# A change to a kernel

A Trainium2 kernel in Tile. Each change is traced through the code before it is run; then its result is given, and at the end why.

## The inputs

From the reference program:

~~~python
kernel_name = 'mk_sandwich_d1_jaxref_r8_0d89ff'
~~~

The reference program's inputs, by name, type and shape:

~~~text
L0_attn_x: float32 [16, 256, 128]
L0_attn_w_qkv: float32 [128, 384]
L0_attn_w_out: float32 [128, 128]
L0_attn_b_out: float32 [128]
L0_ffn_ln1_w: float32 [2, 128]
L0_ffn_ln1_b: float32 [2, 128]
L0_ffn_ln2_w: float32 [2, 128]
L0_ffn_ln2_b: float32 [2, 128]
L0_ffn_wq: float32 [2, 128, 128]
L0_ffn_wk: float32 [2, 128, 128]
L0_ffn_wv: float32 [2, 128, 128]
L0_ffn_wo: float32 [2, 128, 128]
L0_ffn_bq: float32 [2, 128]
L0_ffn_bk: float32 [2, 128]
L0_ffn_bv: float32 [2, 128]
L0_ffn_bo: float32 [2, 128]
L0_ffn_gate_w: float32 [2, 128, 8]
L0_ffn_gate_b: float32 [2, 8]
L0_ffn_e_w1: float32 [2, 8, 128, 512]
L0_ffn_e_b1: float32 [2, 8, 512]
L0_ffn_e_w2: float32 [2, 8, 512, 128]
L0_ffn_e_b2: float32 [2, 8, 128]
~~~

## The kernel

This version passes the check below. Parts that the changes do not touch are left out, as marked.

~~~python
import math
from contextlib import ExitStack
import concourse.bass as bass
import concourse.tile as tile
from concourse import mybir
from concourse.masks import make_identity
from concourse._compat import with_exitstack
F32 = mybir.dt.float32
F32R = mybir.dt.float32r
BF16 = mybir.dt.bfloat16
I32 = mybir.dt.int32
AF = mybir.ActivationFunctionType
ALU = mybir.AluOpType
AX = mybir.AxisListType
PSUM = bass.MemoryType.PSUM
B, T, D = 16, 256, 128
H, HD = 16, 8
L, E, DFF = 2, 8, 512
P = 128
NF = DFF // P
EPS = 1e-5
SCALE = 1.0 / math.sqrt(HD)
NEG = -(2.0 ** 100)
# ... lines 24 to 39 stand in the diff
    tc: tile.TileContext,
    x: bass.AP,
    vecs: bass.AP,
    rows: bass.AP,
# ... lines 44 to 55 stand in the diff
    nc = tc.nc
    const = ctx.enter_context(tc.tile_pool(name="const", bufs=1))
    work = ctx.enter_context(tc.tile_pool(name="work", bufs=2))
    small = ctx.enter_context(tc.tile_pool(name="small", bufs=4))
    ps_s = ctx.enter_context(tc.tile_pool(name="ps_s", bufs=1, space=PSUM))
    ps_a = ctx.enter_context(tc.tile_pool(name="ps_a", bufs=1, space=PSUM))
    ps_m = ctx.enter_context(tc.tile_pool(name="ps_m", bufs=2, space=PSUM))
    dram = ctx.enter_context(tc.tile_pool(name="dram", bufs=1, space=bass.MemoryType.DRAM))
    z = [const.tile([P, 2, D], F32, name=f"z_{b}") for b in range(B)]
    hT2 = [const.tile([P, 2 * T], F32, name=f"hT2_{g}") for g in range(B // 2)]
# ... lines 66 to 77 stand in the diff
    row = const.tile([P, NROW], F32, name="row")
    nc.scalar.dma_start(wqk_sb[:, 0], wqk[0])
    nc.scalar.dma_start(vec, vecs)
    nc.scalar.dma_start(wvo_sb[:, 0], wvo[0])
    nc.sync.dma_start(row, rows.partition_broadcast(P))
    for a in range(1, 3):
        nc.scalar.dma_start(wqk_sb[:, a], wqk[a])
# ... lines 85 to 92 stand in the diff
    nc.vector.memset(pick, 0.0)
    for a in range(2):
        h = slice(64 * a, 64 * a + 64)
        for u in range(2):
# ... lines 97 to 105 stand in the diff
            out=mask_q[:, c], in_=mask_q[:, c], compare_op=ALU.is_ge, fill=NEG, base=0,
            pattern=[[-1, P]], channel_multiplier=1,
        )
    mask_h = const.tile([P, 4, 64], BF16, name="mask_h")
    for a in range(2):
        h = slice(64 * a, 64 * a + 64)
        nc.gpsimd.tensor_copy(mask_h[h], mask_q[h, :, h])
    NQ = 4
    qk_rows = [const.tile([P, NJ, 2, T], F32R, name=f"qk_rows_{i}") for i in range(NQ)]
    minus = work.tile([2, NJ * T], F32, tag="hl", name="minus", bufs=1)
    nc.vector.memset(minus, -1.0)
    cuts_sb = work.tile([2, 2, T], F32, tag="pT", name="cuts_sb", bufs=4)
    nc.sync.dma_start(cuts_sb, cuts)
    for i in range(NQ):
        nc.vector.memset(qk_rows[i][:, 0:4].bitcast(F32), 0.0)
        nc.gpsimd.memset(qk_rows[i][:, 4:8].bitcast(F32), 0.0)
        for r in range(2):
            o = 64 * r + ROWMAX
            nc.sync.dma_start(
                qk_rows[i][o : o + 2, :, 1].bitcast(F32), minus.rearrange("p (j t) -> p j t", j=NJ)
            )
            o = 64 * r + ROWCUT
            nc.sync.dma_start(
                qk_rows[i][o : o + 9 : 8].rearrange("p j w t -> p j (w t)").bitcast(F32),
                cuts_sb.rearrange("p w t -> p (w t)").unsqueeze(1).to_broadcast([2, NJ, 2 * T]),
            )
    NV = 2
    va = [const.tile([P, 4, H, 32], F32, name=f"va_{i}") for i in range(NV)]
    for v in va:
        nc.gpsimd.memset(v, 0.0)
        for r in range(2):
            nc.gpsimd.memset(v[:, :, 8 * r : 8 * r + 8, 16 * r + 1 : 16 * r + 2], 1.0)
    def stats(mv, src, tag):
        for i in range(mv.shape[1]):
            st = small.tile([P, 6], F32, tag="st", name=f"st_{tag}_{i}")
            nc.vector.bn_stats(st, src[:, i])
            nc.vector.bn_aggr(mv[:, i], st)
    def rsqrt_of(mv, tag):
        n = mv.shape[1]
        rs = small.tile([P, n], F32, tag=f"rs{n}", name=f"rs_{tag}")
        nc.gpsimd.tensor_scalar(rs, mv[:, :, 1], EPS, None, ALU.add)
        nc.gpsimd.tensor_tensor(rs, rs, nhalf[:, 0:n], ALU.pow)
        return rs
    def shift_of(mv, rs, tag):
        n = mv.shape[1]
        sh = small.tile([P, n], F32, tag=f"sh{n}", name=f"sh_{tag}")
        nc.vector.scalar_tensor_tensor(sh, mv[:, :, 0], -1.0, rs, ALU.mult, ALU.mult)
        return sh
    def scaled(dst, src, rs, sh):
        for i in range(src.shape[1]):
            nc.scalar.activation(
                dst[:, i], src[:, i], AF.Identity, bias=sh[:, i : i + 1], scale=rs[:, i : i + 1]
            )
    def normalized(dst, src, tag):
        mv = moments(src.shape[1], tag)
        stats(mv, src, tag)
        rs = rsqrt_of(mv, tag)
        for i in range(src.shape[1]):
            nc.vector.tensor_scalar(
                dst[:, i], src[:, i], mv[:, i, 0:1], rs[:, i : i + 1], ALU.subtract, ALU.mult
            )
    def moments(n, tag):
        return small.tile([P, n, 2], F32, tag=f"mv{n}", name=f"mv_{tag}")
    def transposed(srcs, tag):
        pt = ps_m.tile([P, 4, P], F32, tag="m", name=f"pt_{tag}")
        for i, src in enumerate(srcs):
            nc.tensor.transpose(pt[:, i], src, ident)
        return pt[:, 0 : len(srcs)].rearrange("p i t -> p (i t)")
    TILES = [(None, 0), (0, 0), (0, 2), (None, 4), (0, 4), (0, 6)]
    def scores_max(n, i, mx, tag):
        u, j0 = TILES[n]
        nj = 4 if u is None else 2
        q, k = qk_rows[i % NQ][:, :, 0], qk_rows[i % NQ][:, :, 1]
        sc = ps_s.tile([P, NA, 512], F32, tag="s1", name=f"s1_{tag}")
        s = sc.rearrange("p a (j k) -> p a j k", j=nj)
        for c in range(2):
            for a in range(NA):
                h = slice(64 * a, 64 * a + 64)
                o = 64 * c if u is None else P + 64 * c
                nc.tensor.matmul(
                    s[:, a, :, o : o + 64], pick[h, c], mask_h[h, 0:nj],
                    start=(c == 0), stop=False, skip_group_check=True,
                )
        for j in range(nj):
            for a in range(NA):
                rows_a = slice(64 * a, 64 * a + ROWMAX)
                qs = q[rows_a, j0 + j, 0:P] if u is None else q[rows_a, j0 + j, P:]
                ks = k[rows_a, j0 + j, 0:P] if u is None else k[rows_a, j0 + j]
                nc.tensor.matmul(
                    s[:, a, j], qs, ks, start=False, stop=(j == nj - 1), skip_group_check=True
                )
        nc.vector.tensor_reduce(
            mx[:, 0 if u is None else 1, :, j0 : j0 + nj], s, AX.X, ALU.max
        )
    def scores_exp(n, i, tag):
# ... lines 201 to 203 left out
        sc = ps_s.tile([P, NA, 512], F32, tag="s2", name=f"s2_{tag}")
        s = sc.rearrange("p a (j q) -> p a j q", j=nj)
        for j in range(nj):
            for a in range(NA):
                rows_a = slice(64 * a, 64 * a + ROWMAX + 2)
                ks = k[rows_a, j0 + j, P:] if u is None else k[rows_a, j0 + j, 0:P]
                qs = q[rows_a, j0 + j, P:] if u is None else q[rows_a, j0 + j]
                nc.tensor.matmul(
                    s[:, a, j], ks, qs, start=(j == 0), stop=(j == nj - 1), skip_group_check=True
                )
        pT = work.tile([P, NA, 512], F32, tag="pT", name=f"pT_{tag}", bufs=4)
        nc.scalar.activation(pT, sc, AF.Exp, scale=SCALE)
        p = pT.rearrange("p a (j q) -> p a j q", j=nj)
        for a in range(NA):
            diag = p[:, a, :, 0:P]
            nc.gpsimd.affine_select(
                out=diag, in_=diag, compare_op=ALU.is_ge, fill=0.0, base=0,
                pattern=[[0, nj], [1, P]], channel_multiplier=-1,
            )
        return p
    def weighted(n, b, p, av, first):
# ... lines 225 to 228 left out
        for j in range(nj):
            for a in range(NA):
# ... lines 231 to 233 left out
                nc.tensor.matmul(
                    o[:, P:] if u is None else o, v[:, i, 8 * par + 4 * a + jj % 4], p[:, a, j],
                    start=(c not in first), stop=False, skip_group_check=True,
                )
                first.add(c)
    NT = len(TILES)
    EARLY, MAIN, LATE = 0, 1, 2
    class Plan:
        def __init__(self):
            self.steps = []
        def put(self, slot, fn, phase=LATE):
            self.steps.append((slot, phase, len(self.steps), fn))
        def emit(self):
            with tc.manual_schedule():
                for _, _, _, fn in sorted(self.steps, key=lambda s: s[:3]):
                    fn()
    def plan_norm(plan, slots, src, dst, tag):
        st = {}
        def first():
            st["mv"] = moments(2, tag)
            stats(st["mv"], src(), tag)
        def second():
            st["rs"] = rsqrt_of(st["mv"], tag)
        def third():
            sh = shift_of(st["mv"], st["rs"], tag)
            scaled(dst(), src(), st["rs"], sh)
        plan.put(slots[0], first)
        plan.put(slots[1], second, EARLY)
        plan.put(slots[2], third)
    def plan_pair(plan, i, a, sources, applied, hT_of, done=None):
        s0, g = NT * i, i // 2
        st = {}
        def normed(k):
            if k == 0:
                st["xn"] = work.tile([P, 4, D], F32, tag="xn", name=f"xn_{i}", bufs=1)
            return st["xn"][:, 2 * k : 2 * k + 2]
        def transpose():
            st["pt"] = transposed([st["xn"][:, k] for k in range(4)], f"i{i}")
        def to_hT():
            st["hT"] = work.tile([P, 2 * T], F32, tag="hT", name=f"hT_{i}")
            hT_of(st["hT"], st["pt"])
        def project(w):
            if w == 1:
                st["hl"] = work.tile([P, 4, 2, T], F32, tag="hl", name=f"hl_{i}", bufs=1)
            st["pp"] = ps_m.tile([P, 2, T], F32, tag="p", name=f"pp_{i}_{w}", bufs=1)
            nc.tensor.matmul(st["pp"], wqk_sb[:, a, w], st["hT"], start=True, stop=True)
        def bias(w):
            c = (C_BQ, C_BK)[w] + a
            return vec[:, c : c + 1]
        def high(w):
            nc.scalar.activation(
                st["hl"][:, 2 * w].bitcast(F32R), st["pp"], AF.Identity, bias=bias(w)
            )
        def low(w):
            nc.vector.scalar_tensor_tensor(
                st["hl"][:, 2 * w + 1], st["pp"], bias(w), st["hl"][:, 2 * w],
                ALU.add, ALU.subtract,
            )
        def place(k):
            for n in range(4):
                q, kk = n // 2, 2 + n % 2
                nc.sync.dma_start(
                    qk_rows[(i + k) % NQ][n : P : 8].bitcast(F32),
                    st["hl"][:, q : kk + 1 : kk - q, k],
                )
        def values():
            st["pv"] = ps_m.tile([P, 4, D], F32, tag="m", name=f"pv_{i}")
            for k in range(4):
                nc.tensor.matmul(
                    st["pv"][:, k], st["hT"][:, k * P : (k + 1) * P], wvo_sb[:, a, 0],
# ... lines 304 to 312 left out
        for k in range(2):
            slot = s0 - 34 + 6 * k
            plan_norm(
                plan, (slot, slot + 1, slot + 1), lambda k=k: sources(k), lambda k=k: normed(k),
                f"i{i}_{k}",
            )
            if applied:
                plan.put(s0 - 19 + 6 * k, lambda k=k: applied(k))
        plan.put(s0 - 24, transpose)
        plan.put(s0 - 24, to_hT)
        plan.put(s0 - 22, lambda: project(1))
        plan.put(s0 - 20, lambda: high(1))
        plan.put(s0 - 19, lambda: low(1))
        plan.put(s0 - 18, lambda: project(0))
        plan.put(s0 - 18, lambda: high(0))
        plan.put(s0 - 15, lambda: low(0))
        plan.put(s0 - 15, lambda: place(0))
        plan.put(s0 - 11, lambda: place(1))
        plan.put(s0 - 2, values)
        plan.put(s0 - 1, to_va)
    def plan_sequence(plan, i, a, b, tag, after):
        s0 = NT * i
        st = {}
        first = set()
        def maximum(n):
            if n == 0:
                st["mx"] = small.tile([P, 2, NA, NJ], F32, tag="mx", name=f"mx_{tag}")
            scores_max(n, i, st["mx"], f"{tag}_{n}")
        def transpose_max():
            st["pm"] = ps_m.tile([P, 512], F32, tag="m", name=f"pm_{tag}")
            for u in range(2):
                nc.tensor.transpose(
                    st["pm"][0:H, u * P : (u + 1) * P],
                    st["mx"][:, u].rearrange("p a j -> p (a j)"), ident,
                )
        def high_max():
            st["hi"] = work.tile([H, T], F32R, tag="mhi", name=f"mhi_{tag}")
            nc.scalar.activation(st["hi"], st["pm"][0:H, 0:T], AF.Identity)
        def low_max():
            lo = work.tile([H, T], F32, tag="mlo", name=f"mlo_{tag}")
            hi = st["hi"].bitcast(F32)
            nc.vector.tensor_tensor(lo, st["pm"][0:H, 0:T], hi, ALU.subtract)
            for n, src in enumerate((hi, lo)):
                nc.sync.dma_start(
                    qk_rows[i % NQ][ROWMAX + n : P : 64, :, 0].bitcast(F32), src
                )
        def exps(n):
            if n == 0:
                st["av"] = ps_a.tile([P, 2, T], F32, tag="a", name=f"av_{tag}")
            st["p", n] = scores_exp(n, i, f"{tag}_{n}")
        def evict():
            st["at"] = work.tile([P, 2, T], F32, tag="at", name=f"at_{tag}")
            nc.scalar.copy(st["at"], st["av"])
        def compact():
            st["y"] = work.tile([P, T], F32, tag="y", name=f"y_{tag}")
            st["sums"] = work.tile([P, 32], F32, tag="sums", name=f"sums_{tag}")
            nc.sync.dma_start(st["sums"], st["at"][1:P:16])
            nc.sync.dma_start(st["y"], st["at"][0:P:2])
        def inverse():
            inv = dram.tile([8, 2 * T], F32, tag="inv", name=f"inv_{tag}", bufs=2)
            nc.vector.reciprocal(st["sums"], st["sums"])
            nc.sync.dma_start(inv.rearrange("r (c k) -> (r c) k", k=32), st["sums"])
            st["inv"] = inv
        def spread():
            st["r"] = work.tile([P, T], F32, tag="r", name=f"r_{tag}")
            for t in range(2):
                nc.sync.dma_start(
                    st["r"][t:P:2],
                    st["inv"][:, t * T : (t + 1) * T].unsqueeze(1).to_broadcast([8, HD, T]),
                )
        def divide():
            nc.gpsimd.tensor_tensor(st["y"], st["y"], st["r"], ALU.mult)
        def project_out():
            po = ps_m.tile([P, 512], F32, tag="m", name=f"po_{tag}")
            for k in range(2):
                nc.tensor.matmul(
                    po[:, k * D : (k + 1) * D], st["y"][:, k * P : (k + 1) * P], wvo_sb[:, a, 1],
                    start=True, stop=True,
                )
            st["po"] = po[:, 0 : 2 * D].rearrange("p (k d) -> p k d", k=2)
        def products(n):
            for k in (n, n + 1):
                weighted(k, b, st["p", k], st["av"], first)
        for n in range(NT):
            plan.put(s0 - 10 + n, lambda n=n: maximum(n), MAIN)
            plan.put(s0 + n, lambda n=n: exps(n), MAIN)
        for n in range(0, NT, 2):
            plan.put(s0 + n + 3, lambda n=n: products(n))
        plan.put(s0 - 4, transpose_max)
        plan.put(s0 - 4, high_max)
        plan.put(s0 - 3, low_max)
        plan.put(s0 + 8, evict)
        plan.put(s0 + 8, compact)
        plan.put(s0 + 10, inverse)
        plan.put(s0 + 12, spread)
# ... lines 408 to 463 stand in the diff
            def bias():
                st["x"] = load_x(b, "xr", 2)
                st["ao"] = work.tile([P, 2, D], F32, tag="ao", name=f"ao_{b}")
                bo = row[:, R_BOUT : R_BOUT + D].unsqueeze(1).to_broadcast([P, 2, D])
                nc.vector.tensor_tensor(st["ao"], po(), bo, ALU.add)
            def an():
                st["an"] = work.tile([P, 2, D], F32, tag="an", name=f"an_{b}")
                return st["an"]
            def residual():
                nc.gpsimd.tensor_tensor(st["an"], st["x"], st["an"], ALU.add)
                nc.sync.dma_start(x1_dram[b], st["an"])
            plan.put(s, bias)
            plan_norm(plan, (s + 1, s + 3, s + 3), lambda: st["ao"], an, f"a{b}")
            plan.put(s + 7, residual)
            plan_norm(plan, (s + 9, s + 12, s + 12), lambda: st["an"], lambda: z[b], f"z{b}")
        for g in range(B // 2):
            def source(k, g=g):
                return x0[2 * g + k]
            plan_pair(plan, 2 * g, 0, source, None, lambda dst, pt: nc.scalar.copy(dst, pt))
# ... lines 483 to 489 stand in the diff
        bv = work.tile([P, P], F32, tag="bv", name=f"bv_{l}")
        nc.vector.tensor_scalar(bv, ones, vec[:, C_BV + l : C_BV + l + 1], None, ALU.mult)
        pb = ps_m.tile([P, 512], F32, tag="m", name=f"pbv_{l}")
        nc.tensor.matmul(pb[:, 0:D], bv, wvo_sb[:, 1 + l, 1], start=True, stop=True)
        bo = const.tile([P, D], F32, name=f"bo_{l}")
        o = R_BO + l * D
        nc.vector.tensor_tensor(bo, pb[:, 0:D], row[:, o : o + D], ALU.add)
        def to_hT(dst, pt):
            nc.scalar.activation(
                dst, pt, AF.Identity,
                bias=vec[:, C_LN1B + l : C_LN1B + l + 1], scale=vec[:, C_LN1W + l : C_LN1W + l + 1],
            )
        def after(plan, s, b, po):
            st = {}
            g, k = divmod(b, 2)
            h = hT2[g][:, k * T : (k + 1) * T]
# ... lines 506 to 512 stand in the diff
            def affine():
                nc.scalar.activation(
                    h, st["pt"], AF.Identity,
                    bias=vec[:, C_LN2B + l : C_LN2B + l + 1],
                    scale=vec[:, C_LN2W + l : C_LN2W + l + 1], accum_out=hs[:, b : b + 1],
                )
            plan.put(s, residual)
            plan_norm(plan, (s + 1, s + 3, s + 3), lambda: z[b], zn, f"c{l}_{b}")
            plan.put(s + 4, transpose)
            plan.put(s + 5, affine)
            finish(plan, s + 8, b, h)
        for g in range(B // 2):
            def source(k, g=g):
                return z[2 * g + k]
# ... lines 527 to 535 stand in the diff
            st["pg"] = ps_m.tile([P, 512], F32, tag="m", name=f"pg0_{b}")
            for k in range(2):
                nc.tensor.matmul(
                    st["pg"][:, k * E : (k + 1) * E], h[:, k * P : (k + 1) * P], gw_sb[:, 0],
                    start=True, stop=True,
                )
        def logits():
            gb = row[:, R_GB : R_GB + E].unsqueeze(1).to_broadcast([P, 2, E])
            nc.vector.tensor_tensor(
                lg_tok[:, 2 * b : 2 * b + 2],
                st["pg"][:, 0 : 2 * E].rearrange("p (k e) -> p k e", k=2), gb, ALU.add,
# ... lines 547 to 597 stand in the diff
            st["hb"] = work.tile([P, P], F32, tag="hb", name=f"hb_{b}")
            nc.gpsimd.tensor_scalar(st["hb"], ones, hs[:, b : b + 1], 1.0 / T, ALU.mult, ALU.mult)
        def gate():
            st["pg"] = ps_m.tile([P, 512], F32, tag="m", name=f"pg1_{b}")
            nc.tensor.matmul(st["pg"][:, 0:E], st["hb"], gw_sb[:, 1], start=True, stop=True)
        def logits():
            nc.vector.tensor_tensor(
                lg_seq[:, b], st["pg"][:, 0:E], row[:, R_GB + E : R_GB + 2 * E], ALU.add
            )
        plan.put(s - 2, spread)
        plan.put(s, gate)
        plan.put(s + 1, logits)
# ... lines 610 to 650 stand in the diff
def kernel(**inputs):
    import numpy as np
    import concourse.bacc as bacc
    from concourse.bass_utils import run_bass_kernel_spmd
    a = {k.removeprefix("L0_"): np.asarray(v) for k, v in inputs.items()}
    def ffn(name):
        return a[f"ffn_{name}"]
    w_qkv = a["attn_w_qkv"]
    wq = np.stack([w_qkv[:, 0:D], *ffn("wq")])
    wk = np.stack([w_qkv[:, D : 2 * D], *ffn("wk")])
    wv = np.stack([w_qkv[:, 2 * D :], *ffn("wv")])
    wo = np.stack([a["attn_w_out"], *ffn("wo")])
    qk_order = np.arange(D).reshape(NA, NJ, HD).transpose(0, 2, 1).ravel()
    v_order = np.arange(D).reshape(NA, 2, 4, HD).transpose(1, 0, 2, 3).ravel()
    o_order = np.arange(D).reshape(NA, 2, 2, 2, HD).transpose(0, 3, 1, 4, 2).ravel()
    zero = np.zeros((1, D), np.float32)
    bq = np.concatenate([zero, ffn("bq")])[:, qk_order]
    bk = np.concatenate([zero, ffn("bk")])[:, qk_order]
# ... lines 669 to 682 stand in the diff
        "x": a["attn_x"],
        "vecs": vecs,
        "rows": rows,
# ... lines 686 to 697 stand in the diff
    ins, args = {}, []
    for name, v in arrays.items():
        v = np.ascontiguousarray(v)
        ins[f"in_{name}"] = v
        args.append(
            nc.dram_tensor(f"in_{name}", v.shape, mybir.dt.from_np(v.dtype), kind="ExternalInput").ap()
        )
    args.append(nc.dram_tensor("out_0", (B, T, D), F32, kind="ExternalOutput").ap())
    with tile.TileContext(nc) as tc:
        sandwich_kernel(tc, *args)
    res = run_bass_kernel_spmd(nc, [ins], core_ids=[0])
    return res.results[0]["out_0"]
~~~

## The check

Each version is built for the chip and then run in the instruction-level simulator with its race detector on. The run must end, and the outputs must be finite and agree with the reference within bounds. A version can fail by a data race, a semaphore race, a deadlock, NaN or inf, wrong values, a read of memory that it has not written, or a refusal by the build. The simulator fills memory that was never written with NaN and refuses most reads of bytes that still belong to an earlier tile. Tile gives a tile its slot at its first write; tiles of one tag take their slots in the order in which the code first writes them, while other ready work may be reordered; a deadlock over slots is found when the kernel is built.

## Change 1, to the kernel above

~~~diff
--- before.py
+++ after.py
@@ -24,16 +24,25 @@
 BIG = 3.0e38
 NA, NJ = 2, 8
 ROWMAX, ROWCUT = 60, 4
+TR = 256
+NB = B * T // TR
+NTILE = 2 * B * T // TR + E - 1
 C_LN1W, C_LN1B, C_LN2W, C_LN2B = 0, L, 2 * L, 3 * L
 C_BQ = 4 * L
 C_BK = C_BQ + 1 + L
 C_BV = C_BK + 1 + L
-C_B1 = C_BV + L
-NVEC = C_B1 + E * NF
+NVEC = C_BV + L
 R_BOUT, R_BO = 0, D
 R_GB = R_BO + L * D
 R_IOTA = R_GB + L * E
-NROW = R_IOTA + E
+R_BASE = R_IOTA + E
+R_STEP = R_BASE + E
+R_LESS = R_STEP + NB
+R_TILE = R_LESS + E * E
+NROW = R_TILE + NTILE
+W_2, W_B1 = DFF, 2 * DFF
+W_B2 = W_B1 + NF
+NW = W_B2 + D
 @with_exitstack
 def sandwich_kernel(
     ctx: ExitStack,
@@ -44,12 +53,8 @@
     wqk: bass.AP,
     wvo: bass.AP,
     gw: bass.AP,
-    b2: bass.AP,
-    w1_tok: bass.AP,
-    w2_tok: bass.AP,
-    w1_seq: bass.AP,
-    w2_seq: bass.AP,
-    b1_seq: bass.AP,
+    w_tok: bass.AP,
+    w_seq: bass.AP,
     cuts: bass.AP,
     out: bass.AP,
 ):
@@ -66,12 +71,17 @@
     lg_tok = const.tile([P, 2 * B, E], F32, name="lg_tok")
     lg_seq = const.tile([P, B, E], F32, name="lg_seq")
     hs = const.tile([P, B], F32, name="hs")
+    oh_tok = const.tile([P, 2, 2 * B, E], F32, name="oh_tok")
+    w_tok2 = const.tile([P, 2 * B, 2], F32, name="w_tok2")
+    at_tok = const.tile([P, 2 * B, 2], F32, name="at_tok")
+    x_rows = dram.tile([E * NB * TR, D], F32, name="x_rows")
+    y_rows = dram.tile([NTILE * TR, D], F32, name="y_rows")
     x1_dram = [dram.tile([P, 2, D], F32, name=f"x1_{b}") for b in range(B)]
     def load_x(b, tag, bufs):
         t = work.tile([P, 2, D], F32, tag=tag, name=f"{tag}_{b}", bufs=bufs)
         nc.sync.dma_start(t, x[b].rearrange("(i p) d -> p i d", p=P))
         return t
-    x0 = {b: load_x(b, "x0", 5) for b in range(4)}
+    x0 = {b: load_x(b, "x0", 6) for b in range(4)}
     wqk_sb = const.tile([P, 3, 2, P], F32, name="wqk_sb")
     wvo_sb = const.tile([P, 3, 2, D], F32, name="wvo_sb")
     vec = const.tile([P, NVEC], F32, name="vec")
@@ -85,8 +95,6 @@
         nc.scalar.dma_start(wvo_sb[:, a], wvo[a])
     gw_sb = const.tile([P, L, E], F32, name="gw_sb")
     nc.scalar.dma_start(gw_sb, gw)
-    b2_sb = const.tile([E, L, D], F32, name="b2_sb")
-    nc.scalar.dma_start(b2_sb, b2)
     ident = const.tile([P, P], F32, name="ident")
     make_identity(nc, ident)
     pick = const.tile([P, 2, P], BF16, name="pick")
@@ -97,9 +105,16 @@
             nc.vector.tensor_copy(pick[h, u, 64 * u : 64 * u + 64], ident[h, h])
     ones = const.tile([P, P], F32, name="ones")
     nc.gpsimd.memset(ones, 1.0)
+    before = const.tile([P, P], F32, name="before")
+    nc.gpsimd.affine_select(
+        out=before, in_=ones, compare_op=ALU.is_gt, fill=0.0, base=0, pattern=[[1, P]],
+        channel_multiplier=-1,
+    )
+    zeros = work.tile([P, 8 * D], F32, tag="w", name="zeros", bufs=3)
+    nc.gpsimd.memset(zeros, 0.0)
     nhalf = const.tile([P, 4], F32, name="nhalf")
     nc.gpsimd.memset(nhalf, -0.5)
-    mask_q = const.tile([P, 4, P], BF16, name="mask_q")
+    mask_q = work.tile([P, 4, P], BF16, tag="an", name="mask_q")
     nc.gpsimd.memset(mask_q, 0.0)
     for c in range(4):
         nc.gpsimd.affine_select(
@@ -408,56 +423,41 @@
         plan.put(s0 + 14, divide)
         plan.put(s0 + 16, project_out)
         after(plan, s0 + 16, b, lambda: st["po"])
-    def top2(lg, n, tag):
+    def top2(lg, oh, w, pos, tag):
+        n = lg.shape[1]
         io = row[:, R_IOTA : R_IOTA + E].unsqueeze(1).to_broadcast([P, n, E])
-        def stile(w, name):
-            return small.tile([P, n, w], F32, tag=f"{name}_{n}", name=f"{name}_{tag}", bufs=1)
-        rows_of = work.tile([P, 4, n, E], F32, tag="hl", name=f"top_{tag}", bufs=1)
-        tmp, rest = rows_of[:, 2], rows_of[:, 3]
-        oh, mxs, pos = [], [], stile(2, "pos")
-        src = lg
-        for k in range(2):
-            mk = stile(1, f"mk{k}")
+        st = {}
+        def stile(k, name, width=1):
+            st[name, k] = small.tile(
+                [P, n, width], F32, tag=f"{name}{k}_{n}", name=f"{name}{k}_{tag}", bufs=1
+            )
+            return st[name, k]
+        def largest(k):
+            src = st["rest", 0] if k else lg
+            mk, tmp = stile(k, "mk"), stile(k, "tmp", E)
             nc.vector.tensor_reduce(mk, src, AX.X, ALU.max)
             nc.vector.tensor_tensor(tmp, src, mk.to_broadcast([P, n, E]), ALU.is_equal)
             nc.vector.tensor_tensor(tmp, tmp, io, ALU.mult)
-            nc.vector.tensor_reduce(pos[:, :, k : k + 1], tmp, AX.X, ALU.min)
-            o = rows_of[:, k]
+        def place(k):
+            nc.vector.tensor_reduce(pos[:, :, k : k + 1], st["tmp", k], AX.X, ALU.min)
             nc.vector.tensor_tensor(
-                o, io, pos[:, :, k : k + 1].to_broadcast([P, n, E]), ALU.is_equal
-            )
-            oh.append(o)
-            mxs.append(mk)
+                oh[k], io, pos[:, :, k : k + 1].to_broadcast([P, n, E]), ALU.is_equal
+            )
             if k == 0:
-                src = rest
-                nc.vector.scalar_tensor_tensor(src, o, -BIG, lg, ALU.mult, ALU.add)
-        w = stile(2, "w2")
-        ex = stile(1, "ex")
-        nc.vector.tensor_tensor(ex, mxs[1], mxs[0], ALU.subtract)
-        nc.scalar.activation(ex, ex, AF.Exp)
-        nc.vector.tensor_scalar(w[:, :, 0:1], ex, 1.0, None, ALU.add)
-        nc.vector.reciprocal(w[:, :, 0:1], w[:, :, 0:1])
-        nc.vector.tensor_tensor(w[:, :, 1:2], ex, w[:, :, 0:1], ALU.mult)
-        for k in range(2):
-            nc.vector.tensor_tensor(
-                oh[k], oh[k], w[:, :, k : k + 1].to_broadcast([P, n, E]), ALU.mult
-            )
-        return oh, w, pos
-    def add_b2(l, b, cws, tag):
-        pc = ps_m.tile([P, 512], F32, tag="m", name=f"pc_{tag}")
-        cT = small.tile([E, 2 * P], F32, tag="cT", name=f"cT_{tag}", bufs=2)
-        for i in range(2):
-            nc.tensor.transpose(pc[0:E, i * P : (i + 1) * P], cws[i], ident)
-        nc.vector.tensor_copy(cT, pc[0:E, 0 : 2 * P])
-        pb = ps_m.tile([P, 512], F32, tag="m", name=f"pb_{tag}")
-        for i in range(2):
-            nc.tensor.matmul(
-                pb[:, i * D : (i + 1) * D], cT[:, i * P : (i + 1) * P], b2_sb[:, l],
-                start=True, stop=True,
-            )
-        nc.vector.tensor_tensor(
-            z[b], z[b], pb[:, 0 : 2 * D].rearrange("p (i d) -> p i d", i=2), ALU.add
-        )
+                rest = stile(0, "rest", E)
+                nc.vector.scalar_tensor_tensor(rest, oh[0], -BIG, lg, ALU.mult, ALU.add)
+        def exp():
+            ex = stile(0, "ex")
+            nc.vector.tensor_tensor(ex, st["mk", 1], st["mk", 0], ALU.subtract)
+            nc.scalar.activation(ex, ex, AF.Exp)
+        def weigh():
+            ex = st["ex", 0]
+            nc.vector.tensor_scalar(w[:, :, 0:1], ex, 1.0, None, ALU.add)
+            nc.vector.reciprocal(w[:, :, 0:1], w[:, :, 0:1])
+            nc.vector.tensor_tensor(w[:, :, 1:2], ex, w[:, :, 0:1], ALU.mult)
+        return [
+            lambda: largest(0), lambda: place(0), lambda: largest(1), exp, lambda: place(1), weigh
+        ]
     def attention_0(plan):
         def after(plan, s, b, po):
             st = {}
@@ -483,7 +483,7 @@
             for b in (2 * g, 2 * g + 1):
                 if b + 4 < B:
                     def load(b=b):
-                        x0[b + 4] = load_x(b + 4, "x0", 5)
+                        x0[b + 4] = load_x(b + 4, "x0", 6)
                     plan.put(NT * 2 * g - 26 + 2 * (b % 2), load)
                 plan_sequence(plan, b, 0, b, f"0_{b}", after)
     def layer_attention(plan, l, i0, finish):
@@ -506,7 +506,8 @@
             def residual():
                 nc.vector.tensor_tensor(z[b], z[b], po(), ALU.add)
             def zn():
-                st["zn"] = work.tile([P, 2, D], F32, tag="an", name=f"zn{l}_{b}")
+                st["zn"] = work.tile([P, 2, D], F32, tag="x0", name=f"zn{l}_{b}", bufs=6)
+                zns[b] = st["zn"]
                 return st["zn"]
             def transpose():
                 st["pt"] = transposed([st["zn"][:, k] for k in range(2)], f"c{l}_{b}")
@@ -527,9 +528,32 @@
             def biased(k, g=g):
                 zk = z[2 * g + k]
                 nc.gpsimd.tensor_tensor(zk, zk, bo.unsqueeze(1).to_broadcast([P, 2, D]), ALU.add)
+            if l == 1:
+                for k in range(2):
+                    plan_combine(plan, NT * 2 * g - 40 + 6 * k, 2 * g + k)
             plan_pair(plan, i0 + 2 * g, 1 + l, source, biased, to_hT)
             for b in (2 * g, 2 * g + 1):
                 plan_sequence(plan, i0 + b, 1 + l, b, f"{1 + l}_{b}", after)
+    def plan_combine(plan, s, b):
+        st = {}
+        def gather():
+            st["y"] = work.tile([P, 4, D], F32, tag="w", name=f"yg_{b}", bufs=3)
+            for i in range(4):
+                nc.gpsimd.indirect_dma_start(
+                    st["y"][:, i], None, y_rows,
+                    bass.IndirectOffsetOnAxis(
+                        ap=ix_y[:, 2 * b + i // 2, i % 2 : i % 2 + 1], axis=0
+                    ),
+                )
+        def add():
+            for i in range(4):
+                zt = z[b][:, i // 2]
+                nc.vector.scalar_tensor_tensor(
+                    zt, st["y"][:, i], w_tok2[:, 2 * b + i // 2, i % 2 : i % 2 + 1], zt,
+                    ALU.mult, ALU.add,
+                )
+        plan.put(s, gather)
+        plan.put(s + 4, add)
     def finish_tok(plan, s, b, h):
         st = {}
         def gate():
@@ -547,51 +571,171 @@
             )
         plan.put(s, gate)
         plan.put(s + 1, logits)
+        if b % 2:
+            plan_rows(plan, s + 6, b // 2)
+    taken = [row[:, R_BASE : R_BASE + E]]
+    zns = {}
+    def plan_rows(plan, s, g):
+        n = slice(4 * g, 4 * g + 4)
+        oh = [oh_tok[:, k, n] for k in range(2)]
+        st = {}
+        def pos():
+            st["pos"] = small.tile([P, 4, 2], F32, tag="pos4", name=f"pos_{g}")
+            return st["pos"]
+        steps = top2(lg_tok[:, n], oh, w_tok2[:, n], pos(), f"t{g}")
+        def both():
+            st["m"] = small.tile([P, 4, E], F32, tag="both", name=f"both_{g}", bufs=2)
+            nc.vector.tensor_tensor(st["m"], oh[0], oh[1], ALU.add)
+        def rank():
+            pr = ps_m.tile([P, 512], F32, tag="m", name=f"pr_{g}")
+            st["pr"] = pr[:, 0 : 5 * E].rearrange("p (i e) -> p i e", e=E)
+            nc.tensor.matmul(
+                st["pr"][:, 0:4], before, st["m"], start=True, stop=False, skip_group_check=True
+            )
+            for i in range(4):
+                nc.tensor.matmul(
+                    st["pr"][:, i + 1 :], ones,
+                    st["m"][:, i : i + 1].to_broadcast([P, 4 - i, E]),
+                    start=False, stop=(i == 3), skip_group_check=True,
+                )
+        def address():
+            rk = small.tile([P, 4, E], F32, tag="rk", name=f"rk_{g}", bufs=1)
+            base = taken[0]
+            nc.vector.tensor_tensor(
+                rk, st["pr"][:, 0:4], base.unsqueeze(1).to_broadcast([P, 4, E]), ALU.add
+            )
+            taken[0] = small.tile([P, E], F32, tag="taken", name=f"taken_{g}", bufs=2)
+            nc.vector.tensor_tensor(taken[0], st["pr"][:, 4], base, ALU.add)
+            tmp = small.tile([P, 4, E], F32, tag="rk_oh", name=f"rk_oh_{g}", bufs=1)
+            for k in range(2):
+                nc.vector.tensor_tensor(tmp, rk, oh[k], ALU.mult)
+                nc.vector.tensor_reduce(at_tok[:, n, k : k + 1], tmp, AX.X, ALU.add)
+            st["ix"] = small.tile([P, 4, 2], I32, tag="ix", name=f"ix_{g}", bufs=2)
+            nc.vector.tensor_copy(st["ix"], at_tok[:, n])
+        def scatter(i):
+            for k in range(2):
+                put = nc.gpsimd.indirect_dma_start(
+                    x_rows,
+                    bass.IndirectOffsetOnAxis(ap=st["ix"][:, i, k : k + 1], axis=0),
+                    zns[2 * g + i // 2][:, i % 2], None,
+                ).ins
+                tc.declare_no_dep(put, group="rows", reason="distinct rows")
+                tc.add_to_no_dep_group("rows", put)
+                puts.append(put)
+                nc.gpsimd.memset(apart, 0.0)
+        for i, fn in enumerate(steps):
+            plan.put(s + i // 3, fn)
+        plan.put(s + 1, both)
+        plan.put(s + 4, rank)
+        plan.put(s + 5, address)
+        for i in range(4):
+            plan.put(s + 6 + i, lambda i=i: scatter(i))
+    puts = []
+    apart = const.tile([1, 1], F32, name="apart")
     plan = Plan()
     attention_0(plan)
+    fill = x_rows.rearrange("(c p r) d -> c p (r d)", p=P, r=8)
+    for c in range(fill.shape[0]):
+        plan.put(3 * c, lambda c=c: nc.sync.dma_start(fill[c], zeros))
     layer_attention(plan, 0, B, finish_tok)
     plan.emit()
-    oh, _, _ = top2(lg_tok, 2 * B, "t")
-    cw_tok = oh[0]
-    nc.vector.tensor_tensor(cw_tok, oh[0], oh[1], ALU.add)
-    for b in range(B):
-        add_b2(0, b, [cw_tok[:, 2 * b + k] for k in range(2)], f"t{b}")
-    def second_matmul(gT, w2, ntile, tag, n):
-        pool, kind = ((ps_a, "a"), (ps_m, "m"))[n % 2]
-        po = pool.tile([P, 4, D], F32, tag=kind, name=f"pe_{tag}")
-        for i in range(ntile):
+    def expert(w, e, tag):
+        t = work.tile([P, NW], F32, tag="w", name=f"w_{tag}", bufs=3)
+        nc.sync.dma_start(t, w[bass.ds(e, 1)].squeeze(0))
+        return (
+            t[:, 0:W_2], t[:, W_2:W_B1].rearrange("p (f d) -> p f d", f=NF), t[:, W_B1:W_B2],
+            t[:, W_B2:NW],
+        )
+    def run_expert(w, h, n, tag):
+        w1, w2, b1, _ = w
+        gs = work.tile([P, NF, T], F32, tag="pT", name=f"gs_{tag}", bufs=4)
+        for f2 in range(NF // 2):
+            ph = ps_s.tile([P, 2, 512], F32, tag=f"s{1 + f2}", name=f"ph_{tag}_{f2}")
+            for q in range(2):
+                f = 2 * f2 + q
+                nc.tensor.matmul(
+                    ph[:, q, 0:T], w1[:, f * P : (f + 1) * P], h, start=True, stop=True
+                )
+                nc.scalar.activation(gs[:, f], ph[:, q, 0:T], AF.Gelu, bias=b1[:, f : f + 1])
+        pool, kind, bufs = ((ps_a, "a", 1), (ps_m, "p", 1))[n % 2]
+        po = pool.tile([P, 4, D], F32, tag=kind, name=f"pe_{tag}", bufs=bufs)
+        for i in range(2):
             for f in range(NF):
                 nc.tensor.matmul(
-                    po[:, i], gT[f // 2][:, f % 2, i * P : (i + 1) * P], w2[:, f],
+                    po[:, i], gs[:, f, i * P : (i + 1) * P], w2[:, f],
                     start=(f == 0), stop=(f == NF - 1),
                 )
-        return po
-    def expert(tag):
-        w = work.tile([P, 2, DFF], F32, tag="w", name=f"w_{tag}", bufs=3)
-        return w[:, 0], w[:, 1].rearrange("p (f d) -> p f d", f=NF)
-    for e in range(E):
-        w1, w2 = expert(f"t{e}")
-        nc.sync.dma_start(w1, w1_tok[e])
-        nc.sync.dma_start(w2, w2_tok[e])
-        for g in range(B // 2):
-            tag = f"{g}_{e}"
-            gT = []
-            for f2 in range(NF // 2):
-                ph = ps_s.tile([P, 2, 512], F32, tag=f"s{1 + f2}", name=f"ph_{tag}_{f2}")
-                gT.append(work.tile([P, 2, 2 * T], F32, tag="pT", name=f"gT_{tag}_{f2}", bufs=4))
-                for k in range(2):
-                    f = 2 * f2 + k
-                    nc.tensor.matmul(
-                        ph[:, k], w1[:, f * P : (f + 1) * P], hT2[g], start=True, stop=True
-                    )
-                    c = C_B1 + e * NF + f
-                    nc.scalar.activation(gT[f2][:, k], ph[:, k], AF.Gelu, bias=vec[:, c : c + 1])
-            po = second_matmul(gT, w2, 4, tag, g)
-            for i in range(4):
-                zt = z[2 * g + i // 2][:, i % 2]
-                nc.vector.scalar_tensor_tensor(
-                    zt, po[:, i], cw_tok[:, 4 * g + i, e : e + 1], zt, ALU.mult, ALU.add
-                )
+        return po[:, 0:2]
+    def small_op(shape, name, fn):
+        t = small.tile(shape, F32, tag=name, name=name, bufs=1)
+        fn(t)
+        return t
+    base = row[:, R_BASE : R_BASE + E]
+    count = small_op([P, E], "count", lambda t: nc.vector.tensor_tensor(
+        t, taken[0], base, ALU.subtract))
+    over = small_op([P, E, NB], "over", lambda t: nc.vector.tensor_tensor(
+        t, count.unsqueeze(2).to_broadcast([P, E, NB]),
+        row[:, R_STEP : R_STEP + NB].unsqueeze(1).to_broadcast([P, E, NB]), ALU.is_gt))
+    tiles = small_op([P, E], "tiles", lambda t: nc.vector.tensor_reduce(t, over, AX.X, ALU.add))
+    less = small_op([P, E, E], "less", lambda t: nc.vector.tensor_tensor(
+        t, tiles.unsqueeze(1).to_broadcast([P, E, E]),
+        row[:, R_LESS : R_LESS + E * E].rearrange("p (e f) -> p e f", f=E), ALU.mult))
+    first = small_op([P, E], "first", lambda t: nc.vector.tensor_reduce(t, less, AX.X, ALU.add))
+    end = small_op([P, E], "end", lambda t: nc.vector.tensor_tensor(t, first, tiles, ALU.add))
+    way = small_op([P, E], "way", lambda t: nc.vector.scalar_tensor_tensor(
+        t, first, float(TR), base, ALU.mult, ALU.subtract))
+    number = row[0:1, R_TILE : R_TILE + NTILE]
+    table = [1, NTILE, E]
+    past = small_op(table, "past", lambda t: nc.vector.tensor_tensor(
+        t, end[0:1].unsqueeze(1).to_broadcast(table), number.unsqueeze(2).to_broadcast(table),
+        ALU.is_le))
+    mine = small_op([1, NTILE, 1], "mine", lambda t: nc.vector.tensor_reduce(t, past, AX.X, ALU.add))
+    nc.vector.tensor_scalar(mine, mine, float(E - 1), None, ALU.min)
+    shown = small_op([1, NTILE, 1], "shown", lambda t: nc.vector.tensor_scalar(
+        t, mine, -float(E), None, ALU.add))
+    nc.vector.tensor_tensor(
+        past, row[0:1, R_IOTA : R_IOTA + E].unsqueeze(1).to_broadcast(table),
+        shown.to_broadcast(table), ALU.is_equal)
+    nc.vector.tensor_tensor(past, past, way[0:1].unsqueeze(1).to_broadcast(table), ALU.mult)
+    block = small_op([1, NTILE, 1], "block", lambda t: nc.vector.tensor_reduce(
+        t, past, AX.X, ALU.add))
+    nc.vector.scalar_tensor_tensor(
+        block[:, :, 0], block[:, :, 0], -1.0 / TR, number, ALU.mult, ALU.add)
+    nc.vector.tensor_scalar(block, block, float(E * NB - 1), None, ALU.min)
+    ix_tile = const.tile([1, NTILE, 2], I32, name="ix_tile")
+    nc.vector.tensor_copy(ix_tile[:, :, 0:1], mine)
+    nc.vector.tensor_copy(ix_tile[:, :, 1:2], block)
+    ix_y = const.tile([P, 2 * B, 2], I32, name="ix_y")
+    for k in range(2):
+        step = work.tile([P, 2 * B, E], F32, tag="hl", name=f"step_{k}", bufs=1)
+        nc.vector.tensor_tensor(
+            step, oh_tok[:, k], way.unsqueeze(1).to_broadcast([P, 2 * B, E]), ALU.mult)
+        to = small_op([P, 2 * B, 1], "to", lambda t: nc.vector.tensor_reduce(
+            t, step, AX.X, ALU.add))
+        nc.vector.tensor_tensor(ix_y[:, :, k : k + 1], at_tok[:, :, k : k + 1], to, ALU.add)
+    x_blocks = x_rows.rearrange("(c i p) d -> c p i d", i=2, p=P)
+    y_blocks = y_rows.rearrange("(c i p) d -> c p i d", i=2, p=P)
+    for m in range(NTILE):
+        e = nc.sync.value_load(ix_tile[0:1, m, 0:1], min_val=0, max_val=E - 1)
+        c = nc.sync.value_load(ix_tile[0:1, m, 1:2], min_val=0, max_val=E * NB - 1)
+        w = expert(w_tok, e, f"t{m}")
+        xt = work.tile([P, 2, D], F32, tag="x0", name=f"xt_{m}", bufs=6)
+        load = nc.sync.dma_start(xt, x_blocks[bass.ds(c, 1)].squeeze(0)).ins
+        if m == 0:
+            for put in puts:
+                tc.add_manual_dep(
+                    load, put.name,
+                    mybir.DependencyInfo(mybir.DependencyClass.Sync, mybir.DependencyReason.DATA),
+                )
+        h = work.tile([P, T], F32, tag="hT", name=f"ht_{m}")
+        nc.scalar.activation(
+            h, transposed([xt[:, i] for i in range(2)], f"t{m}"), AF.Identity,
+            bias=vec[:, C_LN2B : C_LN2B + 1], scale=vec[:, C_LN2W : C_LN2W + 1],
+        )
+        po = run_expert(w, h, m, f"t{m}")
+        y = work.tile([P, 2, D], F32, tag="ao", name=f"y_{m}")
+        nc.vector.tensor_tensor(y, po, w[3].unsqueeze(1).to_broadcast([P, 2, D]), ALU.add)
+        nc.gpsimd.dma_start(y_blocks[m], y)
     def finish_seq(plan, s, b, h):
         st = {}
         def spread():
@@ -610,41 +754,29 @@
     plan = Plan()
     layer_attention(plan, 1, 0, finish_seq)
     plan.emit()
-    oh, we, pos = top2(lg_seq, B, "s")
+    oh_seq = work.tile([P, 2, B, E], F32, tag="hl", name="oh_seq", bufs=1)
+    we = const.tile([P, B, 2], F32, name="we")
+    pos = const.tile([P, B, 2], F32, name="pos")
+    for fn in top2(lg_seq, [oh_seq[:, k] for k in range(2)], we, pos, "s"):
+        fn()
     ix = const.tile([1, B, 2], I32, name="ix")
     nc.vector.tensor_scalar(ix, pos[0:1], float(E), None, ALU.add)
-    cw_seq = oh[0]
-    nc.vector.tensor_tensor(cw_seq, oh[0], oh[1], ALU.add)
-    for b in range(B):
-        add_b2(1, b, [cw_seq[:, b]] * 2, f"s{b}")
     for b in range(B):
         g, i = divmod(b, 2)
         h = hT2[g][:, i * T : (i + 1) * T]
         for k in range(2):
             tag = f"s{b}_{k}"
             e = nc.sync.value_load(ix[0:1, b, k : k + 1], min_val=0, max_val=E - 1)
-            w1, w2 = expert(tag)
-            b1 = work.tile([P, NF], F32, tag="b1", name=f"b1_{tag}", bufs=4)
-            nc.sync.dma_start(b1, b1_seq[bass.ds(e, 1)].squeeze(0))
-            nc.sync.dma_start(w1, w1_seq[bass.ds(e, 1)].squeeze(0))
-            nc.sync.dma_start(w2, w2_seq[bass.ds(e, 1)].squeeze(0))
-            gs = work.tile([P, NF, T], F32, tag="pT", name=f"gs_{tag}", bufs=4)
-            gT = [gs[:, 0:2], gs[:, 2:4]]
-            for f2 in range(NF // 2):
-                ph = ps_s.tile([P, 2, 512], F32, tag=f"s{1 + f2}", name=f"ph_{tag}_{f2}")
-                for q in range(2):
-                    f = 2 * f2 + q
-                    nc.tensor.matmul(
-                        ph[:, q, 0:T], w1[:, f * P : (f + 1) * P], h, start=True, stop=True
-                    )
-                    nc.scalar.activation(gs[:, f], ph[:, q, 0:T], AF.Gelu, bias=b1[:, f : f + 1])
-            po = second_matmul(gT, w2, 2, tag, k)
+            w = expert(w_seq, e, tag)
+            po = run_expert(w, h, k, tag)
+            y = work.tile([P, 2, D], F32, tag="ao", name=f"y_{tag}")
+            nc.vector.tensor_tensor(y, po, w[3].unsqueeze(1).to_broadcast([P, 2, D]), ALU.add)
             nc.vector.scalar_tensor_tensor(
-                z[b], po[:, 0:2], we[:, b, k : k + 1], z[b], ALU.mult, ALU.add
+                z[b], y, we[:, b, k : k + 1], z[b], ALU.mult, ALU.add
             )
         x1 = work.tile([P, 2, D], F32, tag="xr", name=f"x1_{b}", bufs=2)
         nc.sync.dma_start(x1, x1_dram[b])
-        o = work.tile([P, 2, D], F32, tag="o", name=f"o_{b}")
+        o = work.tile([P, 2, D], F32, tag="an", name=f"o_{b}")
         normalized(o, z[b], f"o{b}")
         nc.gpsimd.tensor_tensor(o, o, x1, ALU.add)
         nc.sync.dma_start(out[b].rearrange("(i p) d -> p i d", p=P), o)
@@ -669,14 +801,16 @@
     bv = ffn("bv")[:, o_order]
     b1 = ffn("e_b1").reshape(L, E, NF, P)
     vecs = np.concatenate(
-        [ffn("ln1_w").T, ffn("ln1_b").T, ffn("ln2_w").T, ffn("ln2_b").T, bq.T, bk.T, bv.T,
-         b1[0].reshape(E * NF, P).T], 1,
+        [ffn("ln1_w").T, ffn("ln1_b").T, ffn("ln2_w").T, ffn("ln2_b").T, bq.T, bk.T, bv.T], 1,
     )
     rows = np.concatenate(
         [a["attn_b_out"], ffn("bo").ravel(), ffn("gate_b").ravel(),
-         np.arange(E, dtype=np.float32) - E]
-    )
-    w2 = ffn("e_w2").reshape(L, E, NF, P, D).transpose(0, 1, 3, 2, 4)
+         np.arange(E) - E, np.arange(E) * (NB * TR), np.arange(NB) * TR,
+         (np.arange(E)[None] < np.arange(E)[:, None]).ravel(), np.arange(NTILE)]
+    ).astype(np.float32)
+    w2 = ffn("e_w2").reshape(L, E, NF, P, D).transpose(0, 1, 3, 2, 4).reshape(L, E, P, NF * D)
+    b2 = np.broadcast_to(ffn("e_b2")[:, :, None], (L, E, P, D))
+    experts = np.concatenate([ffn("e_w1"), w2, b1.transpose(0, 1, 3, 2), b2], 3)
     half = np.arange(T).reshape(1, T) // 64 - 2 * np.arange(2).reshape(2, 1)
     cuts = np.stack([half == 0, np.where(half == 1, NEG, 0.0)], 1).astype(np.float32)
     arrays = {
@@ -686,12 +820,8 @@
         "wqk": np.stack([wq[:, :, qk_order], wk[:, :, qk_order]], 2),
         "wvo": np.stack([wv[:, :, v_order], wo[:, o_order]], 2),
         "gw": ffn("gate_w").transpose(1, 0, 2),
-        "b2": ffn("e_b2").transpose(1, 0, 2),
-        "w1_tok": ffn("e_w1")[0],
-        "w2_tok": w2[0],
-        "w1_seq": ffn("e_w1")[1],
-        "w2_seq": w2[1],
-        "b1_seq": b1[1].transpose(0, 2, 1),
+        "w_tok": experts[0],
+        "w_seq": experts[1],
         "cuts": cuts,
     }
     nc = bacc.Bacc("TRN2", target_bir_lowering=False, num_devices=1)
~~~

### Trace

1. Hunks in order.
 - Constants: TR=256, NB=16, NTILE=39. NVEC=16, NROW=535, NW=1156.
 - Signature: `w_tok` and `w_seq` replace six arguments.
 - Buffers: `oh_tok`, `w_tok2`, `at_tok`, DRAM `x_rows` [32768,128] and `y_rows` [9984,128]. Tag "x0" goes from 5 to 6 slots.
 - `before` and `zeros` (tag "w") are added. `mask_q` moves to tag "an". `b2_sb` goes.
 - `top2` becomes a list of steps.
 - `zn` moves from "an" to "x0" and is kept in `zns`.
 - `plan_combine` and `plan_rows` are added: rank in a PSUM "m" bank, scatter, no-dep group.
 - The zero fill joins the first plan. Dense token experts become 39 gathered tiles with runtime indices.
 - Sequence experts use `run_expert`. Host packing changes.

2. Does SBUF still fit? The bytes are added per partition.
 - Const: z 16384, hT2 16384, qk_rows 65536, va 16384, wqk and wvo 6144, row 2144, oh_tok 2048, lg 1536, five 512-byte tiles 2560, bo 1024, the small rest about 1730. Sum about 131.9 K.
 - Work: pT 16384, w 3×4640=13920 (4624 padded), hl 8192, x0 6144, hT 4096, at 4096, nine 2 KiB tags (an, xr, ao, xn, mhi, mlo, y, r, and bv with hb) 18432, sums 256. Sum 71520.
 - Small: about 6.8 K, with `past` 1248 and the n=16 `top2` tiles 1728 the largest.
 - Total about 210.2 K against about 212,800, the Trainium skill's about 208 KiB left on trn2 after DMA scratch. It fits by under 3 KiB, if the few omitted lines allocate nothing.
 - PSUM: s1 and s2 take 4 banks, a 1, m 2, p 1. That is 8 of 8; `run_expert` asks tag "p" with `bufs=1` as `project` does.

3. Is the fill complete and before the scatters? `"(c p r) d -> c p (r d)"` with p=128, r=8 gives 1024 rows a chunk, 32 chunks at slots 0 to 93. `zeros` is [P,1024], which matches. For b=1 in layer 0, s0=6·17=102 and the finish base is 102+16+8; `plan_rows` starts at 132 and its first scatter is at 138. The fills are outside the puts' no-dep exemption, so the first put waits for them, and later puts sit behind it on the gpsimd queue inside `manual_schedule`.

4. `top2` per group: steps 0–2 go to slot s, 3–5 to s+1, and `both` is put at s+1 after them, so `place(1)` has written `oh[1]`. `largest(1)` reads `st["rest", 0]`, written by `place(0)`. `exp` reads both `mk`. `weigh` fills `w_tok2[:, n]`. Logits for the odd b land five slots before s. All names have an earlier writer.

5. Rank: does `start=True` on columns 0..3 damage column 4? `before[k,p]` is 1 for p−k>0, so the first matmul counts earlier tokens of the same 128-row block. It clears the bank's bits. For i=0 the ones matmul covers 1..4: 1..3 add, 4 finds its bit clear and overwrites. i=1 covers 2..4, i=3 only 4. Per the Trainium skill's account of `has_written`, that gives prefix sums and the total in column 4. The total is equal on all partitions because the weights are ones.

6. Address: `taken[0]` starts as row BASE (e·4096) and is replaced each group from the old tile; two slots suffice since only old and new live together. A token's two experts are distinct, so an expert holds at most 4096 rows and every scattered row is distinct and within 32768. This makes the no-dep claim between puts true.

7. Can tag "x0" deadlock with `zn` held for scatters? Let S be the odd sequence's output slot. The even `zn` is first written at S−3 and last read by `scatter(1)` at S+21; the odd one runs from S+3 to S+23. Six tiles later for the even one is S−3+36=S+33, for the odd one S+39. Both come after the release, so the fixed order never asks for a slot still owed a later instruction. The last `x0` loads finish use before layer 0.

8. Could the tile loads read `x_rows` before the scatters land? Puts exempt each other. The code adds `for put in puts: tc.add_manual_dep(load, put.name, ...)` with a Sync class, for m=0 only. Load m=1 is on the same sync engine, and xt tiles share tag "x0", whose first writes follow code order; the waits of load 0 therefore precede its issue. The order comes from waits already met on that sequencer, not from DMA completion order. The `reason` keyword is absent; no printed line shows that it is mandatory.

9. The tile table. `over` counts thresholds 0,256,… below the count: ceil(count/256). `less` holds f<e, so `first` is the exclusive prefix and `end` the inclusive one. `mine` counts `end <= m`, skipping empty experts. `way` is first·256−base, so block = m − way/256 = m − first + 16e. With first=0, m=0, e=0 the block is 0. Past the last real tile, `mine` is 8 and clipped to 7; block is 112+(m−first₇), clipped to 127. Both stay within the `value_load` bounds. At most 32+7=39 tiles are needed. Every block reads filled rows, so there is no NaN.

10. `ix_y` = at + way[e]: e·4096+rank+first·256−e·4096 = first·256+rank, the row in `y_rows`. All 39 tiles are written by `nc.gpsimd.dma_start(y_blocks[m], y)`, and the gathers read the whole tracked tile `y_rows`, so Tile orders them after the stores.

11. `run_expert`: w1 is columns 0..511, w2 512..1023, b1 1024..1027, b2 1028..1155; the host concatenates in that order, 512+512+4+128=1156. `ph[:, q, 0:T]` uses one bank per q. In `po`, group i=0 ends before i=1's start clears bits. The y add has one PSUM input. LN2 scale and bias of layer 0 are applied per feature after the transpose, as `affine` does.

12. Combine: slots 12g−40 and −34 gather, adds at −36 and −30; `plan_norm` reads z at −34 and −28. The sum is in place before that read, and `biased` follows at −19 and −13. "w" has three slots for gathers of 2 KiB.

13. `mask_q` in "an": its last readers are the `mask_h` copies, before any `an_b`. `o_` in "an" and y in "ao" rotate normally.

14. Does the number of `value_load`s matter? There are now 78 plus 32 on sync, against 32. Register limits are not stated and bacc allocates registers, so this remains a residual risk and not a finding.

15. Weighing: no certain fault emerges. The riskiest access is the reading of `x_rows` after mutually unordered scatters, closed by the manual dependencies on load 0 and the queue order behind it. What remains is SBUF margin under 3 KiB, the builder's register use and the calls for no-dep groups. The forecast is a pass.

Verdict before the run: it passes the check (chance of passing: 77 in 100).

### Result

The version passed the check. It also gave the right result on a Trainium2 chip.

## Why change 1 passed

A near version deadlocked:

~~~text
DeadlockException: Deadlock detected!
Tile x1_2_15304 (needed by I-15305, InstDMACopy from kernel.py::778) is waiting for a slot of tag 'xr' of pool 'work' (bufs=2); all of that tag's slots are held by x1_0_15134, x1_1_15219.
Tile pm_1_7_6133 (needed by I-6134, InstMatmult from kernel.py::359) is waiting for a slot of tag 'm' of pool 'ps_m' (bufs=2); all of that tag's slots are held by pr_0_6117, pt_c0_3_6123.
If the tiles on a line above must be live at the same time, raise bufs= for their tag or give some of them another tag.
  line 836, in kernel: with tile.TileContext(nc) as tc:
~~~

From that version to this one:

~~~diff
--- before.py
+++ after.py
@@ -627,8 +627,8 @@
             plan.put(s + i // 3, fn)
         plan.put(s + 1, both)
-        plan.put(s + 2, rank)
-        plan.put(s + 6, address)
+        plan.put(s + 4, rank)
+        plan.put(s + 5, address)
         for i in range(4):
-            plan.put(s + 7 + i, lambda i=i: scatter(i))
+            plan.put(s + 6 + i, lambda i=i: scatter(i))
     puts = []
     apart = const.tile([1, 1], F32, name="apart")
~~~

The place most easily broken is PSUM tag "m", two slots, under the fixed order of `plan.emit()`. `rank` opens `pr_…`; `address` is its last reader. In layer 0 most other "m" uses repeat every six slots: `transposed` for `c0_…` and `transpose_max` both open a tile at residue 2 modulo 6 and are read at residue 3, filling both slots.

For group 0, s=132. The near version put `rank` at s+2=134 and `address` at 138. At 134 `pt_c0_3` (114+16+4) and `pm_1_7` (138−4) open too: three tiles. The message says the same: `pm_1_7` waits while `pr_0` and `pt_c0_3` hold the slots. Their readers come at 138 and 135, later in the order.

Now `plan.put(s + 4, rank)` gives 136 and `plan.put(s + 5, address)` gives 137. At 136 the only other opener is `project_out` for b=4, whose `residual` reads it in the same slot; `values` falls at 10 modulo 12, and 136 is 4 modulo 12. Two live tiles suffice, and every group keeps these residues. The `xr` line of the message is likely a consequence.

The rule comes from the message and the code: a tile may not wait on holders whose readers stand later in the order, behind work on their own engine that needs that tile.

The trace in hindsight. The pass was forecast for incomplete reasons. Step 7 ran the lifetime test that matters, but only for tag "x0": 115 to 139 and 121 to 141 for the first pair, rightly closed. Tag "m", which gained a tile held across slots, was only counted as banks in step 2 ("m 2"); its overlaps with `pt_c…`, `pm_…` and `po_…` were never run, so the deciding risk stayed untested. Step 2 rested partly on omitted lines allocating nothing. The result settles step 14's register doubt, step 8's doubt over `reason`, and the space margin: the version built, ran in the simulator, and was right on the chip. The passing version has no second fault that the trace named.

To carry over. When a planned step under a manual schedule opens a PSUM tile in a shared two-slot tag and a later slot reads it, list every tile of that tag live between those two slots, with its own last reader, and count those live at once.
